# A change to a kernel

A Trainium2 kernel in raw Bass. Each change is traced through the code before it is run; then its result is given, and at the end why.

## The inputs

From the reference program:

~~~python
kernel_name = 'mk_xattn_ffn_d2_seqx_r4_4afe63'
~~~

The reference program's inputs, by name, type and shape:

~~~text
x: float32 [16, 128, 512]
ctx_1024: float32 [16, 128, 256]
fside_BxSx2_0: float32 [16, 128, 2]
L0_xattn_Wq: float32 [512, 2048]
L0_xattn_Wk: float32 [256, 2048]
L0_xattn_Wv: float32 [256, 2048]
L0_xattn_Wo: float32 [2048, 512]
L0_xattn_gq: float32 [128]
L0_xattn_gk: float32 [128]
L0_ffn_W1: float32 [1024, 512]
L0_ffn_b1: float32 [1024]
L0_ffn_W2: float32 [1024, 1024]
L0_ffn_b2: float32 [1024]
L0_ffn_W3: float32 [512, 1024]
L0_ffn_b3: float32 [512]
L1_xattn_Wq: float32 [512, 512]
L1_xattn_Wkv: float32 [256, 1024]
L1_xattn_Wout: float32 [512, 512]
L1_xattn_bout: float32 [512]
L1_ffn_W_q: float32 [512, 128]
L1_ffn_keys: float32 [2, 64, 64]
L1_ffn_down_embed: float32 [1024, 512]
L1_ffn_up_embed: float32 [1024, 512]
L1_ffn_gate_w: float32 [512, 2048]
L1_ffn_up_w: float32 [512, 2048]
L1_ffn_down_w: float32 [2048, 512]
~~~

## The kernel

This version passes the check below. Parts that the changes do not touch are left out, as marked.

~~~python
from contextlib import ExitStack
import concourse.bass as bass
from concourse import mybir
ALU = mybir.AluOpType
ACT = mybir.ActivationFunctionType
AX = mybir.AxisListType
F32 = mybir.dt.float32
F32R = mybir.dt.float32r
I32 = mybir.dt.int32
U32 = mybir.dt.uint32
P = 128
T = 2048
NB = 16
DM = 512
KD = DM // P
# ... lines 16 to 21 left out
def spots_of(start, text):
    words = text.split()
    out, at = {}, int(1024 * start)
    for name, kb in zip(words[::2], words[1::2]):
        out[name] = at
        at += int(1024 * float(kb))
    return out
# ... lines 29 to 31 left out
def product(pe, out, pairs, first=True, last=True):
    terms = [t for a, b in pairs for t in part_products(a, b)]
    for n, (st, mv) in enumerate(terms):
        mm = pe.matmul(out, st, mv, start=first and n == 0, stop=last and n == len(terms) - 1)
    return mm
def rsqrt_steps(dve, then, out, v, t_a):
    then(dve.tensor_scalar(out.bitcast(I32), v.bitcast(I32), -0.5, float(RSQRT_MAGIC), ALU.mult, ALU.add))
    for n in range(3):
        then(dve.tensor_tensor(t_a, out, out, ALU.mult))
        then(dve.scalar_tensor_tensor(t_a, t_a, -0.5, v, ALU.mult, ALU.mult))
        last = dve.scalar_tensor_tensor(out, t_a, 1.5, out, ALU.add, ALU.mult)
# ... lines 43 to 45 left out
def norm_statistics(dve, then, tiles, x, bn, mv, ln, ln_t):
    for b in range(tiles.start, tiles.stop):
        stats = dve.bn_stats(bn[:, b, :], x[:, b, :])
    then(stats)
    for b in range(tiles.start, tiles.stop):
        stats = dve.bn_aggr(mv[:, b, :], bn[:, b, :])
    then(stats)
# ... lines 53 to 59 stand in the diff
    PIECES_OF_X = (slice(0, 1), slice(1, 2), slice(2, 4), slice(4, 8), slice(8, 12), slice(12, NB))
    spots = spots_of(0, """wq0_hi 8 wq0_lo 8 wq1_hi 8 wq1_lo 8 wk0_hi 4 wk0_lo 4 wk1_hi 4 wk1_lo 4 wv0_hi 4 wv0_lo 4
# ... lines 62 to 68 stand in the diff
        return place(name, shape, dtype, spots[name])
    def parts(name, shape):
        return sb(name + "_hi", shape, F32R), sb(name + "_lo", shape, F32R)
    wqp = [parts(f"wq{g}", [P, KD, G * D]) for g in range(2)]
    wkp = [parts(f"wk{g}", [P, KC, G * D]) for g in range(2)]
    wvp = [parts(f"wv{g}", [P, KC, G * D]) for g in range(2)]
    wop = [parts(f"wo{g}", [P, G, DM]) for g in range(2)]
    stage = [sb(f"stage{i}", [P, 2048], F32) for i in range(3)]
    xres = sb("xres", [P, NB, DM], F32)
    x_in = sb("x_in", [P, DM], F32)
    xn = sb("xn", [P, DM], F32)
    xTp = parts("xT", [P, KD, P])
# ... lines 81 to 88 left out
    prob = [sb(f"prob{g}", [P, G, P], F32) for g in range(2)]
    pT_sb = [sb(f"pT_sb{g}", [P, G * P], F32) for g in range(2)]
# ... lines 91 to 99 stand in the diff
    constants = sb("constants", [P, 3, 2 * G], F32)
# ... lines 101 to 107 stand in the diff
        mixed oT_hi oT_lo""".split()]
    PIECES = ("wq0", "wq1", "wk0", "wk1", "wv0", "wv1", "wo0", "wo1")
    names += [f"{n}_{what}" for n in PIECES for what in ("hi", "cut")]
    S = {n: sem("a_" + n) for n in names}
    def at(n, s):
        return S[n], s + 1
    def there(s):
        return not isinstance(s, int) or 0 <= s < STEPS
    def flat(w):
        return w[:].rearrange("p k w -> p (k w)")
    HOME = {"wq": wqp, "wk": wkp, "wv": wvp, "wo": wop}
    DONE_BY = {"wq0": "q_made0", "wq1": "q_made1", "wk0": "k_made0", "wk1": "k_made1", "wv0": "v_made0", "wv1": "v_made1",
                "wo0": "y_begun", "wo1": "y_ready"}
    def later_tiles(first):
        return xres[:].rearrange("p b d -> p (b d)")[:, first * DM:(first + 4) * DM]
    LANDS = ({"wq0": stage[0][:], "wk": stage[1][:], "wv": stage[2][:], "wq1": later_tiles(4), "wo0": later_tiles(8),
# ... lines 124 to 137 left out
    def split_hi(act, n, h):
# ... lines 139 to 141 left out
        act.activation(home(n, 0), staged(n, h), ACT.Copy).then_inc(S[f"{n}_hi"], 1)
    def split_lo(engine, n, h):
        engine.wait_ge(S[f"{n}_hi"], h + 1)
        engine.tensor_tensor(home(n, 1), staged(n, h), home(n, 0), ALU.subtract).then_inc(S[f"{n}_cut"], 1)
# ... lines 146 to 149 left out
    def all_steps(engine, step, **in_first_half):
        for s in range(FIRST, LOOP0):
            step(s, **in_first_half)
        with engine.Fori(LOOP0, END0) as s:
            step(s, **in_first_half)
        for s in range(END0, LOOP1):
            step(s)
        with engine.Fori(LOOP1, END1) as s:
            step(s)
        for s in range(END1, LAST):
            step(s)
    def sync(sp, ahead):
        x_tiles = x.rearrange("(b p) d -> p b d", p=P)
# ... lines 163 to 173 stand in the diff
            row = sp.snap(((s + NB) % NB) * P)
            sp.dma_start(ctx_in[:], ctxT[:, :, bass.ds(row, P)]).then_inc(S["ctx_loaded"], 16)
        def store(s):
            row, col = sp.snap((s - NB) * P), sp.snap((s - NB) * DM)
            sp.wait_ge(S["y_added"], s + 1)
            sp.dma_start(x1[bass.ds(row, P), :], xres[:].rearrange("p b d -> p (b d)")[:, bass.ds(col, DM)]).then_inc(S["stored"], 16)
        def step(s, second_half=True, storing=True):
            now = s if isinstance(s, int) else None
            if now == FIRST:
                load_res(0)
                load_ctx(0)
                sp.dma_start(ident[:], ident_in).then_inc(S["ident_loaded"], 16)
                load_res(1)
# ... lines 187 to 194 stand in the diff
                store(s - 1)
            if now is not None and AHEAD_FROM <= now < STEPS - 1:
# ... lines 197 to 202 stand in the diff
                    load_res(i)
        for s in range(FIRST, LOOP0):
            step(s, second_half=False, storing=False)
# ... lines 206 to 212 stand in the diff
            step(s)
    def gpsimd(pool, ahead):
        def fetch(n, h, after=()):
            q, k, v, o = (w[h].rearrange("(k p) w -> p k w", p=P) for w in (wq, wk, wv, wo))
            src = {"wq0": q[:, :, 0:G * D], "wq1": q[:, :, G * D:W], "wv": v, "wk": k, "wo0": o[:, 0:G], "wo1": o[:, G:2 * G]}[n]
# ... lines 218 to 220 left out
        def split_ctx(s):
            pool.wait_ge(*at("ctx_hi", s))
            pool.tensor_tensor(ctxp[1][:], ctx_in[:], ctxp[0][:], ALU.subtract).then_inc(S["ctx_split"], 1)
# ... lines 224 to 230 left out
        def root(s):
            pool.wait_ge(*at("stats_ready", s))
            pool.tensor_tensor(ln_t[:], mv[:, 1:2], constants[:, 2, 0:1], ALU.add).then_inc(S["ln_eps"], 1)
            pool.wait_ge(*at("ln_eps", s))
            pool.tensor_tensor(mv[:, 1:2], ln_t[:], constants[:, 1, 0:1], ALU.pow).then_inc(S["ln_ready"], 1)
        def step(s, roots=False):
            now = s if isinstance(s, int) else None
            if now == FIRST:
                for n in ("wq0", "wk", "wq1", "wv", "wo0", "wo1"):
                    fetch(n, 0)
                for i, value in enumerate((D * EPS, -0.5, EPS)):
                    pool.memset(constants[:, i, :], value).then_inc(S["set"], 1)
                pool.wait_ge(S["set"], 3)
                root(0)
                split_ctx(0)
                root(1)
            if there(s):
                means(s, 0)
            if now is not None and AHEAD_FROM < now < STEPS:
                ahead["gpsimd"](pool, now)
            if now == NB - 1:
                split_lo(pool, "wq0", 1)
                fetch("wq1", 1, after=[("wq0", 2)])
                split_lo(pool, "wv0", 1)
            if there(s):
                means(s, 1)
            if now != FIRST and there(s + 1):
                split_ctx(s + 1)
            if roots and now != FIRST:
                root(s + 2)
            if now == 0:
                fetch("wq0", 1, after=[("wq0", 1)])
                fetch("wv", 1, after=[("wk0", 1), ("wk1", 1)])
                fetch("wk", 1, after=[("wv0", 1), ("wv1", 1)])
            if now == NB - 1:
                fetch("wo0", 1, after=[("wk0", 2), ("wk1", 2)])
                fetch("wo1", 1, after=[("wq1", 2)])
        all_steps(pool, step, roots=True)
    def tensor(pe, ahead):
        def turn(out_bank, src, what):
            for j in range(4):
                t = pe.transpose(bank[out_bank][:, j * P:(j + 1) * P], src[:, j * P:(j + 1) * P], ident[:])
            t.then_inc(S[what], 1)
        def turn_x(s):
            if isinstance(s, int) and s == 0:
                pe.wait_ge(S["ident_loaded"], 16)
            pe.wait_ge(*at("xn_ready", s))
            turn(2, xn, "xT_turned")
        def queries(s, g):
            if g == 0:
                pe.wait_ge(*at("xT_lo", s))
            new_weights(pe, s, f"wq{g}")
            pairs = [((xTp[0][:, k, :], xTp[1][:, k, :]), (wqp[g][0][:, k, :], wqp[g][1][:, k, :])) for k in range(KD)]
            product(pe, bank[(7, 3)[g]][:], pairs).then_inc(S[f"q_made{g}"], 1)
        def keys(s, g):
            if isinstance(s, int) and s == 0 and g == 0:
                pe.wait_ge(*at("ctx_split", 0))
            new_weights(pe, s, f"wk{g}")
            pairs = [((ctxp[0][:, k, :], ctxp[1][:, k, :]), (wkp[g][0][:, k, :], wkp[g][1][:, k, :])) for k in range(KC)]
            product(pe, bank[(4, 5)[g]][:], pairs).then_inc(S[f"k_made{g}"], 1)
        def values(s, g):
            if g == 0:
                pe.wait_ge(*at("ctx_split", s))
# ... lines 294 to 297 left out
            new_weights(pe, s, f"wv{g}")
# ... lines 299 to 321 left out
        def turn_p(s, g):
# ... lines 323 to 325 left out
            turn((0, 3)[g], flat(prob[g]), f"p_turned{g}")
# ... lines 327 to 334 left out
        def output(s, g):
            pe.wait_ge(*at(f"oT_lo{g}", s))
            new_weights(pe, s, f"wo{g}")
# ... lines 338 to 348 stand in the diff
                if now == STEPS:
                    ahead["hidden1"](pe, 0, 2)
# ... lines 351 to 390 left out
                ahead["turn_x"](pe, 0, 1)
            if there(s):
# ... lines 393 to 405 stand in the diff
                act.wait_ge(*at("v_made1", s - 1))
            act.activation(ctxp[0][:], ctx_in[:], ACT.Copy).then_inc(S["ctx_hi"], 1)
# ... lines 408 to 418 left out
        def copy_v(s, g):
            act.wait_ge(*at(f"v_made{g}", s))
            act.activation(v_sb[g][:], bank[(6, 3)[g]][:], ACT.Copy).then_inc(S[f"v_copied{g}"], 1)
        def copy_qT(s, g):
            act.wait_ge(*at(f"q_turned{g}", s))
            act.activation(qT_sb[g][:], bank[(1, 0)[g]][:], ACT.Copy).then_inc(S[f"qT_copied{g}"], 1)
# ... lines 425 to 429 left out
                                   accum_out=den[g][:, 0, j:j + 1])
            a.then_inc(S[f"exped{g}"], 1)
# ... lines 432 to 438 stand in the diff
            if there(s) and now != 0:
                copy_v(s, 0)
# ... lines 441 to 462 left out
                split_hi(act, "wv0", 1)
            if now == FIRST:
# ... lines 465 to 471 stand in the diff
            if there(s):
                square_q(s, 1)
# ... lines 474 to 497 left out
            if now == STEPS - 2:
                ahead["split_x_hi"](act, 0, 1)
# ... lines 500 to 506 stand in the diff
            chain[0] = chain[0] + 1
            ins.then_inc(S["s_turn"], 1)
            dve.wait_ge(S["s_turn"], chain[0])
        def statistics(s):
            if isinstance(s, int):
                for i in {0: (0,), 1: (1,), 2: (2,), 4: (3, 4, 5)}.get(s, ()):
                    dve.wait_ge(S[f"xres_loaded{i}"], 16)
            if isinstance(s, int) and s == 1:
# ... lines 515 to 537 stand in the diff
        def norm_k(s, g):
            dve.wait_ge(*at(f"rms_ready{g}", s))
            dve.tensor_tensor(k_sb[g][:].rearrange("p (h d) -> p h d", h=G),
                              bank[(4, 5)[g]][:].rearrange("p (h d) -> p h d", h=G),
                              rms[g][:, 0, G:2 * G].unsqueeze(2).to_broadcast([P, G, D]), ALU.mult
                              ).then_inc(S[f"k_normed{g}"], 1)
        def copy_kT(s, g):
            dve.wait_ge(*at(f"k_turned{g}", s))
            dve.tensor_scalar(kT_sb[g][:], bank[(6, 1)[g]][:], gqk[:, 2:3], None, ALU.mult).then_inc(S[f"kT_copied{g}"], 1)
        def maxima(s, g):
# ... lines 548 to 550 left out
            dve.scalar_tensor_tensor(mx[g][:, 1, :], mx[g][:, 0, :], -1.0, rms[g][:, 0, 0:G], ALU.mult, ALU.mult
                                     ).then_inc(S[f"bias_ready{g}"], 1)
        def normalise(s, g):
            dve.wait_ge(*at(f"exped{g}", s))
            then(dve.reciprocal(den[g][:, 1, :], den[g][:, 0, :]))
            dve.tensor_tensor(prob[g][:], prob[g][:], den[g][:, 1, :].unsqueeze(2).to_broadcast([P, G, P]),
                              ALU.mult).then_inc(S[f"normed{g}"], 1)
# ... lines 558 to 560 left out
        def split_o(s, g):
            dve.wait_ge(*at(f"oT_hi{g}", s))
            dve.tensor_tensor(flat(oTp[g][1]), bank[(0, 6)[g]][:], flat(oTp[g][0]), ALU.subtract).then_inc(S[f"oT_lo{g}"], 1)
        def add_y(s):
            dve.wait_ge(*at("y_ready", s))
            r = xres[:].rearrange("p b d -> p (b d)")[:, bass.ds((s % NB) * DM, DM)]
            dve.tensor_tensor(r, r, bank[0][:], ALU.add).then_inc(S["y_added"], 1)
        def step(s, first_half=False):
            now = s if isinstance(s, int) else None
            dve.sem_clear(S["s_turn"])
            chain[0] = 0
            if there(s - 1):
# ... lines 573 to 580 stand in the diff
                split_lo(dve, "wv0", 0)
                split_lo(dve, "wv1", 0)
# ... lines 583 to 610 left out
            if now == STEPS - 1:
                ahead["layer_norm"](dve, 0, 2)
# ... lines 613 to 622 left out
            if now == STEPS - 1:
                ahead["split_x_lo"](dve, 0, 2)
                ahead["layer_norm"](dve, 0, 3)
# ... lines 626 to 632 stand in the diff
            if there(s):
                copy_kT(s, 0)
# ... lines 635 to 652 left out
            if now == FIRST:
                dve.wait_ge(S["g_loaded"], 32)
# ... lines 655 to 660 left out
        all_steps(dve, step, first_half=True)
    return S, {"sync": sync, "gpsimd": gpsimd, "tensor": tensor, "scalar": scalar, "vector": vector}
def l0_ffn(place, sem, bank, ident, A, x1, w1, b1, w2, b2, w3, b3, x2):
    HID = 1024
    KH = HID // P
    CH = 512
    NC, TPC = T // CH, CH // P
# ... lines 668 to 670 left out
    spots = spots_of(0, "xT_hi 8 xT_lo 8 h1_hi 16 h1_lo 16 " + " ".join(f"w2{n}_hi 4 w2{n}_lo 4" for n in range(6))
# ... lines 672 to 674 left out
    def sb(name, shape, dtype):
        return place("f_" + name, shape, dtype, spots[name])
# ... lines 677 to 682 left out
    x_in = [sb(f"x_in{i}", [P, DM], F32) for i in range(2)]
    res = [sb(f"res{i}", [P, DM], F32) for i in range(2)]
    xTp = parts("xT", [P, KD, CH])
# ... lines 686 to 690 left out
    bn = sb("bn", [P, 6], F32)
    mv = sb("mv", [P, 2, 2], F32)
# ... lines 693 to 697 left out
    S = {n: sem("f_" + n) for n in names}
# ... lines 699 to 726 left out
    def split_hi(act, i):
# ... lines 728 to 730 left out
        act.activation(home(i, 0), raw(i), ACT.Copy).then_inc(S["w_hi"], 1)
    def split_lo(pool, i):
        pool.wait_ge(S["w_hi"], i + 1)
        pool.tensor_tensor(home(i, 1), raw(i), home(i, 0), ALU.subtract).then_inc(S["w_cut"], 1)
    def load_x(sp, c, j):
        row = sp.snap((c * TPC + j) * P)
        if not (isinstance(c, int) and c == 0 and j < 2):
            sp.wait_ge(S["xT_turned"], tile_of(c, j) - 2)
        sp.dma_start(x_in[j % 2][:], x1[bass.ds(row, P), :]).then_inc(S[f"x_loaded{j % 2}"], 16)
# ... lines 740 to 745 left out
    def loads_ahead(sp, s):
        if s == AHEAD_FROM:
            sp.wait_ge(A["stored"], 16 * 8)
            fetch(sp, 0)
            fetch(sp, 1)
        if s == AHEAD_FROM + 3:
            sp.wait_ge(A["stored"], 16 * 11)
# ... lines 753 to 761 left out
    def sync(sp, ahead):
        def load_res(c, j, first=False, last=False):
            row = sp.snap((c * TPC + j) * P)
            if last and j >= 2:
                sp.wait_ge(S["xT_turned"], tile_of(c, j))
            elif not (first and j < 2):
                sp.wait_ge(S[f"stored{j % 2}"], 16 * (2 * c + j // 2))
            there, _ = kept_there(c, j, last)
            sp.dma_start(kept_in(j, last)[:], x1[bass.ds(row, P), :]).then_inc(there, 16)
        def store(c, j, last=False):
            row = sp.snap((c * TPC + j) * P)
            sp.wait_ge(S["y_added"], tile_of(c, j))
            sp.dma_start(x2[bass.ds(row, P), :], kept_in(j, last)[:]).then_inc(S[f"stored{j % 2}"], 16)
        def step(c, first=False):
            load_res(c, 0, first)
            load_res(c, 1, first)
            for j in range(TPC):
                load_x(sp, c + 1, j)
            for j in range(TPC):
                store(c, j)
                if j + 2 < TPC:
                    load_res(c, j + 2, first)
        sp.wait_ge(A["stored"], 16 * NB)
        sp.dma_start(b3r[:], b3).then_inc(S["b3_loaded"], 16)
        step(0, first=True)
# ... lines 787 to 795 left out
        for i in range(2):
            sp.wait_ge(S[f"stored{i}"], 16 * 2 * NC)
    def root(pool, c, j):
        pool.wait_ge(S["stats_ready"], tile_of(c, j))
        pool.tensor_tensor(rooted[:, j % 2:j % 2 + 1], mv[:, j % 2, 1:2], constants[:, 0:1], ALU.add).then_inc(S["eps_added"], 1)
        pool.wait_ge(S["eps_added"], tile_of(c, j))
        pool.tensor_tensor(mv[:, j % 2, 1:2], rooted[:, j % 2:j % 2 + 1], constants[:, 1:2], ALU.pow).then_inc(S["ln_ready"], 1)
    def gpsimd_ahead(pool, s):
        if s == AHEAD_FROM + 1:
            pool.memset(constants[:, 0:1], EPS).then_inc(S["set"], 1)
            pool.memset(constants[:, 1:2], -0.5).then_inc(S["set"], 1)
# ... lines 807 to 810 left out
        if s == 2 * NB - 4:
            pool.wait_ge(S["set"], 2)
# ... lines 813 to 823 left out
        def step(c, first=False, last=False):
            if not first:
                add_bias(c - 1, 2)
                add_bias(c - 1, 3)
            add_bias(c, 0, last)
            add_bias(c, 1, last)
            if not last and not first:
                for j in range(TPC):
                    root(pool, c + 1, j)
# ... lines 833 to 840 left out
        step(0, first=True)
# ... lines 842 to 848 left out
    def turn_x(pe, c, j):
        pe.wait_ge(S["xn_ready"], tile_of(c, j))
        if not (isinstance(c, int) and c == 0 and j < 2):
            pe.wait_ge(S["xT_lo"], tile_of(c, j) - 2)
        for k in range(KD):
            t = pe.transpose(tile_bank(c, j)[:, k * P:(k + 1) * P], x_in[j % 2][:, k * P:(k + 1) * P], ident[:])
        t.then_inc(S["xT_turned"], 1)
    def hidden1(pe, c, m):
# ... lines 857 to 859 left out
        if m == 0:
            pe.wait_ge(S["xT_lo"], tile_of(c, TPC - 1))
# ... lines 862 to 890 left out
        def step(c, first=False, last=False):
            for m in range(BEGUN if first else 0, KH):
                hidden1(pe, c, m)
            for m in range(KH):
                hidden2(c, m, first)
                if m > 0:
                    output(c, m - 1, first)
                if not last and m in (2, 6):
                    turn_x(pe, c + 1, m // 2 - 1)
                    turn_x(pe, c + 1, m // 2)
                if last:
                    ahead["tensor"](pe, m)
            output(c, KH - 1, first)
        step(0, first=True)
# ... lines 905 to 907 left out
    def split_x_hi(act, c, j):
        act.wait_ge(S["xT_turned"], tile_of(c, j))
        out = xTp[0][:, :, j * P:(j + 1) * P]
        act.activation(out, tile_bank(c, j).rearrange("p (k t) -> p k t", k=KD), ACT.Copy).then_inc(S["xT_hi"], 1)
    def hidden_hi(act, c, layer, m):
        if isinstance(c, int) and c == 0 and m == 0:
            if layer == 0:
                act.wait_ge(S["b12_loaded"], 32)
            else:
                act.wait_ge(A["stored"], 16 * NB)
# ... lines 918 to 925 left out
        def step(c, first=False, last=False):
            for m in range(4 if first else 0, KH):
                hidden_hi(act, c, 0, m)
                if first:
                    for i in SLOTS.get((0, m), ()):
                        split_hi(act, i)
                if last:
                    ahead["scalar"](act, 0, m)
            for m in range(KH):
                hidden_hi(act, c, 1, m)
                if first:
                    for i in SLOTS.get((1, m), ()):
                        split_hi(act, i)
                if last:
                    ahead["scalar"](act, 1, m)
                if not last and m in (2, 6):
                    split_x_hi(act, c + 1, m // 2 - 1)
                    split_x_hi(act, c + 1, m // 2)
        step(0, first=True)
# ... lines 945 to 948 left out
    def statistics(dve, c, j):
        dve.wait_ge(S[f"x_loaded{j % 2}"], 16 * (2 * c + j // 2 + 1))
        if not (isinstance(c, int) and c == 0 and j == 0):
            dve.wait_ge(S["stats_ready"], tile_of(c, j) - 1)
        dve.bn_stats(bn[:], x_in[j % 2][:]).then_inc(S["s_turn"], 1)
        chain[0] = chain[0] + 1
        dve.wait_ge(S["s_turn"], chain[0])
        dve.bn_aggr(mv[:, j % 2, :], bn[:]).then_inc(S["stats_ready"], 1)
    def layer_norm(dve, c, j):
        dve.wait_ge(S["ln_ready"], tile_of(c, j))
        dve.tensor_scalar(x_in[j % 2][:], x_in[j % 2][:], mv[:, j % 2, 0:1], mv[:, j % 2, 1:2], ALU.subtract, ALU.mult
                          ).then_inc(S["xn_ready"], 1)
    def split_x_lo(dve, c, j):
        dve.wait_ge(S["xT_hi"], tile_of(c, j))
        hi, lo = (p[:, :, j * P:(j + 1) * P] for p in xTp)
        dve.tensor_tensor(lo, tile_bank(c, j).rearrange("p (k t) -> p k t", k=KD), hi, ALU.subtract).then_inc(S["xT_lo"], 1)
    def hidden_lo(dve, c, layer, m):
# ... lines 966 to 972 left out
        dve.tensor_tensor(lo, relu[m % 2][:], hi, ALU.subtract).then_inc(S["h_lo"], 1)
# ... lines 974 to 978 left out
        def step(c, first=False, last=False):
            dve.sem_clear(S["s_turn"])
            chain[0] = 0
            for m in range(5 if first else 0, KH):
                hidden_lo(dve, c, 0, m)
                if not first and 2 <= m < 2 + TPC:
                    add_y(c - 1, m - 2)
                if last:
                    ahead["vector"](dve, 0, m)
            for m in range(KH):
                if not last and m in (0, 4):
                    statistics(dve, c + 1, m // 2)
                    statistics(dve, c + 1, m // 2 + 1)
                if not last and m in (1, 5):
                    layer_norm(dve, c + 1, m // 2)
                    layer_norm(dve, c + 1, m // 2 + 1)
                hidden_lo(dve, c, 1, m)
                if not last and m in (2, 6):
                    split_x_lo(dve, c + 1, m // 2 - 1)
                    split_x_lo(dve, c + 1, m // 2)
                if last:
                    ahead["vector"](dve, 1, m)
        step(0, first=True)
# ... lines 1002 to 1022 left out
def l1_attention(place, sem, bank, score_banks, ident, over, x2, ctxT, pos, wq, wkv, wo, bo, wr, keys_in, x3):
# ... lines 1024 to 1028 left out
    spots = spots_of(0, """xn 2 xT_hi 2 xT_lo 2 ctx_in 1 ctx_hi 1 ctx_lo 1 qk0 2 qk1 2 rotA0 2 sin2 1 qkT0 4 qkT1 4 v 4 wo_hi 8 wo_lo 8
# ... lines 1030 to 1035 left out
    def sb(name, shape, dtype):
        return place("l_" + name, shape, dtype, spots[name])
# ... lines 1038 to 1041 left out
    xn, bor = (sb(n, [P, DM], F32) for n in ("xn", "bo"))
    x_all = sb("x_all", [P, NB, DM], F32)
    xTp = parts("xT", [P, KD, P])
# ... lines 1045 to 1062 left out
    bn, mv = sb("bn", [P, 6], F32), sb("mv", [P, 2], F32)
    ln_t = sb("ln_t", [P, 1], F32)
# ... lines 1065 to 1082 left out
    S = {n: sem("l_" + n) for n in loads + ["cleared"] + names}
# ... lines 1084 to 1086 left out
    def at(n, s):
        return S[n], s + 1
    def there(s):
        return not isinstance(s, int) or 0 <= s < NB
# ... lines 1091 to 1093 left out
    def all_steps(engine, step):
        for s in range(EVEN):
            step(s)
        with engine.Fori(EVEN, UNEVEN) as s:
            step(s)
        for s in range(UNEVEN, NB):
            step(s)
    def load_x(sp, i):
        tiles = TILES[i]
        sp.dma_start(x_all[:, tiles, :], x2.rearrange("(b p) d -> p b d", p=P)[:, tiles, :]).then_inc(S[f"x_loaded{i}"], 16)
    def load_ctx(sp, s):
        if not (isinstance(s, int) and s == 0):
            sp.wait_ge(*at("ctx_lo", s - 1))
        row = sp.snap(s * P)
        sp.dma_start(ctx_in[:], ctxT[:, :, bass.ds(row, P)]).then_inc(S["ctx_loaded"], 16)
    def load_weights(sp, n):
        if n > 0:
            sp.wait_ge(S["w_cut"], n)
        sp.dma_start(stage[:], (wq, wkv, wo)[n].rearrange("(k p) w -> p k w", p=P)).then_inc(S["w_staged"], 16)
# ... lines 1113 to 1131 left out
    def sync(sp, ahead):
        def store(s):
            row = sp.snap(s * P)
            sp.wait_ge(*at("y_added", s))
            sp.dma_start(x3[bass.ds(row, P), :], x_of(s)).then_inc(S["stored"], 16)
        def step(s):
            if there(s + 2):
                load_ctx(sp, s + 2)
            if there(s - 1):
                store(s - 1)
            if isinstance(s, int) and s == NB - 3:
                sp.wait_ge(*at("q_made", NB - 1))
                ahead["first_load"](sp)
# ... lines 1145 to 1151 left out
        pool.tensor_tensor(ln_t[:], mv[:, 1:2], constants[:, 0:1], ALU.add).then_inc(S["ln_eps"], 1)
        pool.wait_ge(*at("ln_eps", s))
        pool.tensor_tensor(mv[:, 1:2], ln_t[:], constants[:, 1:2], ALU.pow).then_inc(S["ln_ready"], 1)
# ... lines 1155 to 1205 left out
        def step(s):
            if there(s + 1):
                split_ctx(pool, s + 1)
            if there(s + 1) and not (isinstance(s, int) and s == 0):
                by_cosine(pool, s + 1, 0)
            if there(s - 1):
                split_o(pool, s - 1)
            if there(s + 1):
                by_cosine(pool, s + 1, 1)
            if there(s + 2):
                add_bias(pool, s + 2)
            if there(s + 4):
                root(pool, s + 4)
            if there(s - 1):
                root_y(pool, s - 1)
            if isinstance(s, int) and s == 0:
                cut_wo()
            if isinstance(s, int) and s == UNEVEN + 1:
                cut_wr()
# ... lines 1225 to 1394 left out
        def step(s):
            if there(s + 1) and not (isinstance(s, int) and s == 0):
                keys(pe, s + 1)
            if there(s):
                turn_m(pe, s, 1)
                score_shifted(pe, s, 0)
            if there(s - 1):
                output(pe, s - 1)
            if there(s + 1):
                turn_q(pe, s + 1, 0)
            if turned_here(s - 2):
                turn_y(pe, s - 2)
            if isinstance(s, int) and s == NB - 1:
                turn_y(pe, SHORT)
            if there(s):
                score_shifted(pe, s, 1)
            if isinstance(s, int) and s == NB - 1:
                turn_y(pe, SHORT + 1)
                route_queries(pe, 0)
            if there(s + 1):
                turn_k(pe, s + 1, 0)
            no_queries = isinstance(s, int) and s == NB - 2
            if there(s + 2):
                queries(pe, s + 2)
            if no_queries:
                turn_q(pe, s + 1, 1)
                turn_k(pe, s + 1, 1)
            if there(s + 1):
                score(pe, s + 1, 0)
                if not no_queries:
                    turn_k(pe, s + 1, 1)
            if there(s):
                sum_up(pe, s)
            if there(s + 1):
                if not no_queries:
                    turn_q(pe, s + 1, 1)
                values(pe, s + 1)
                turn_m(pe, s + 1, 0)
                score(pe, s + 1, 1)
            if there(s):
                mix(pe, s)
            if there(s + 3):
                turn_x(pe, s + 3)
# ... lines 1438 to 1460 left out
    def ctx_hi(act, s):
# ... lines 1462 to 1538 left out
        def step(s):
            if there(s - 1):
                o_hi(act, s - 1)
            if isinstance(s, int) and s == NB - 1:
                act.wait_ge(*at("v_made", NB - 1))
                ahead["scalar"](act, 0)
            if there(s + 1) and not (isinstance(s, int) and s == 0):
                copy_qk(act, s + 1, 1)
            if there(s):
                exps(act, s, 0)
                maxima_in(act, s, 1)
            if there(s + 1):
                turned_in(act, s + 1, 0, 0)
            if turned_here(s - 2):
                y_hi(act, s - 2)
            if isinstance(s, int) and s == NB - 1:
                y_hi(act, SHORT)
            if there(s):
                exps(act, s, 1)
            if isinstance(s, int) and s == NB - 1:
                y_hi(act, SHORT + 1)
            if there(s + 1):
                turned_in(act, s + 1, 1, 0)
                turned_in(act, s + 1, 1, 1)
            if there(s + 2):
                copy_qk(act, s + 2, 0)
            if there(s + 1):
                turned_in(act, s + 1, 0, 1)
                maxima_in(act, s + 1, 0)
            if there(s + 2):
                ctx_hi(act, s + 2)
            if there(s + 1):
                copy_v(act, s + 1)
            if there(s + 3):
                x_hi(act, s + 3)
            if isinstance(s, int) and s == UNEVEN:
                cut_wr()
# ... lines 1576 to 1595 left out
    def then(dve, ins):
        chain[0] = chain[0] + 1
        ins.then_inc(S["s_turn"], 1)
        dve.wait_ge(S["s_turn"], chain[0])
# ... lines 1600 to 1608 left out
        for part in TWO_PI:
# ... lines 1610 to 1631 left out
    def layer_norm(dve, s):
        if there(s - 1):
            dve.wait_ge(*at("xT_turned", s - 1))
        dve.wait_ge(*at("ln_ready", s))
        dve.tensor_scalar(xn[:], x_of(s), mv[:, 0:1], mv[:, 1:2], ALU.subtract, ALU.mult).then_inc(S["xn_ready"], 1)
# ... lines 1637 to 1641 left out
    def x_lo(dve, s):
        dve.wait_ge(*at("xT_hi", s))
        hi, lo = (p[:].rearrange("p k t -> p (k t)") for p in xTp)
        dve.tensor_tensor(lo, bank[x_bank(s)][:], hi, ALU.subtract).then_inc(S["xT_lo"], 1)
# ... lines 1646 to 1667 left out
    def normalise(dve, s):
# ... lines 1669 to 1672 left out
        dve.tensor_tensor(o_sb[:], bank[7][:], rden[:], ALU.mult).then_inc(S["o_ready"], 1)
# ... lines 1674 to 1686 left out
    def layer_norm_y(dve, t):
        before = t - 2 if isinstance(t, int) and t > SHORT else t - 1
# ... lines 1689 to 1691 left out
        dve.tensor_scalar(yn_of(t)[:], x_of(t), mv_y[:, 0:1], mv_y[:, 1:2], ALU.subtract, ALU.mult).then_inc(S["yn_ready"], 1)
# ... lines 1693 to 1804 left out
INTER, J, CH = 2048, 2, 512
PAIRS, NC, TPC = INTER // (J * P), T // CH, CH // P
W = J * P
NG, ND = KD * W, J * DM
def l1_mlp_experts(place, sem, bank, before, x3, table, gate, up, down, iota, out):
    TOP, NE, SLOTS, PER = 8, 1024, 6, 2
# ... lines 1811 to 1814 left out
    spots = spots_of(96, "stage 12 up0 4 hi0 12 gate0 4") | spots_of(28, "down0 4 down1 4 prod1_hi 2 prod1_lo 2 x_in0 2 x_in1 2")
# ... lines 1816 to 1819 left out
    def sb(name, shape, dtype):
        return place("m_" + name, shape, dtype, spots[name])
# ... lines 1822 to 1826 left out
    x_in = [sb(f"x_in{i}", [P, DM], F32) for i in range(2)]
# ... lines 1828 to 1831 left out
    where = sb("place", [P, 4, 2, TOP], U32)
# ... lines 1833 to 1835 left out
    which = sb("which", [P, 4, TOP], U32)
# ... lines 1837 to 1840 left out
    row = sb("row", [P, NB, TOP], U32)
# ... lines 1842 to 1847 left out
    y, ln, r = before["y"], before["ln"], before["r"]
# ... lines 1849 to 1851 left out
    S = {n: sem("m_" + n) for n in names}
# ... lines 1853 to 1882 left out
    def sync(sp):
        def load_x(t):
            if t >= 2:
                sp.wait_ge(S["dotted"], (t - 1) * TOP // PER)
            sp.dma_start(x_in[t % 2][:], x3[t * P:(t + 1) * P, :]).then_inc(S[f"x_loaded{t % 2}"], 16)
        load_weights(sp, 1)
        sp.wait_ge(S["stored"], 16 * NB)
# ... lines 1890 to 1899 left out
        for t in range(NB):
            sp.wait_ge(S["y_added"], TPC * (PAIRS - 1) * NC + t + 1)
            sp.wait_ge(S["spent"], (t + 1) * TOP // PER)
            sp.dma_start(out[t * P:(t + 1) * P, :], y[:, t, :]).then_inc(S["stored"], 16)
        sp.wait_ge(S["stored"], 2 * 16 * NB)
# ... lines 1905 to 1932 left out
        def step(n, c, slot, previous):
            gate_and_up(pe, n, c, slot, 0)
            down(n - 1, previous, J - 1)
            gate_and_up(pe, n, c, slot, 1)
            down(n, slot, 0)
# ... lines 1938 to 1954 left out
    def cut_first(act, part):
        cols = slice(2 * NG * part, 2 * NG + ND * part)
        act.wait_ge(S["w_staged"], 48)
        act.activation(hi[0][:, cols], stage[:, cols], ACT.Copy).then_inc(S["w_hi"], 1)
    def gates(act, n, j):
# ... lines 1960 to 1964 left out
        act.activation(prodp[j][0][:], gated[j][:], ACT.Copy).then_inc(S["prod_hi"], 1)
# ... lines 1966 to 1970 left out
    def scalar(act):
        def cut(pair):
# ... lines 1973 to 1975 left out
            act.activation(hi[pair % 2][:], stage[:], ACT.Copy).then_inc(S["w_hi"], 1)
# ... lines 1977 to 2013 left out
    def multiply(dve, n, j):
        dve.wait_ge(S["silu_ready"], J * n + j + 1)
        dve.wait_ge(S["up_made"], J * n + j + 1)
        dve.tensor_tensor(gated[j][:], gated[j][:], bank[2 * j + 1][:], ALU.mult).then_inc(S["prod_ready"], 1)
        dve.wait_ge(S["prod_hi"], J * n + j + 1)
        dve.tensor_tensor(prodp[j][1][:], gated[j][:], prodp[j][0][:], ALU.subtract).then_inc(S["prod_lo"], 1)
    def cut_lo(dve, pair, i):
        dve.wait_ge(S["w_hi"], pair + 2 if pair or i == 2 else 1)
        third = slice(i * NG, (i + 1) * NG)
        dve.tensor_tensor(lo[pair % 2][i][:], stage[:, third], hi[pair % 2][:, third], ALU.subtract).then_inc(S["w_cut"], 1)
# ... lines 2024 to 2033 left out
    def vector(dve):
        chain = [0]
        def then(ins):
            chain[0] = chain[0] + 1
            ins.then_inc(S["s_turn"], 1)
            dve.wait_ge(S["s_turn"], chain[0])
# ... lines 2040 to 2083 left out
        def dots(g):
            t = tile_of(g)
            dve.wait_ge(S[f"x_loaded{t % 2}"], 16 * (t // 2 + 1))
# ... lines 2087 to 2109 left out
        for n in range(STEPS):
            dve.sem_clear(S["s_turn"])
            chain[0] = 0
            for j in range(J):
                if n:
                    multiply(dve, n, j)
                if j == 0 and n:
                    if n == 1:
                        dve.wait_ge(S["stored"], 16 * NB)
# ... lines 2119 to 2143 left out
    return out
def build(nc, a, out):
# ... lines 2146 to 2151 stand in the diff
            stage_sems.append(nc.alloc_semaphore(name=name))
            return stage_sems[-1]
# ... lines 2154 to 2158 left out
        bank = [four_banks[:, 512 * i:512 * (i + 1)] for i in range(4)]
        bank += [top.enter_context(nc.psum_tensor(f"bank{i}", [P, 512], F32))[:] for i in range(4, 8)]
        ident = top.enter_context(nc.sbuf_tensor("ident", [P, P], F32))
        base = nc.sbuf_base
# ... lines 2163 to 2169 stand in the diff
        for s in free:
            nc.release_semaphore(s)
            stage_sems.remove(s)
        known, ahead2, programs2 = l1_attention(place, sem, bank, four_banks[:], ident, over, x2, a["ctxT"], a["pos"], a["wq1"], a["wkv"],
                                         a["wo1"], a["bo"], a["wr"], a["keys"], x3)
        ahead3, programs3 = l1_mlp_experts(place, sem, bank, known, x3, a["table"], a["gate"], a["up"], a["down"], a["iota"], out)
# ... lines 2176 to 2249 left out
~~~

## The check

Each version is built for the chip and then run in the instruction-level simulator with its race detector on. The run must end, and the outputs must be finite and agree with the reference within bounds. A version can fail by a data race, a semaphore race, a deadlock, NaN or inf, wrong values, a read of memory that it has not written, or a refusal by the build. The simulator fills memory that was never written with NaN and refuses most reads of bytes that still belong to an earlier tile.

## Change 1, to the kernel above

~~~diff
--- before.py
+++ after.py
@@ -53,7 +53,7 @@
     dve.tensor_copy(ln[:, tiles, 0], mv[:, tiles, 0])
     then(dve.tensor_scalar(ln_t[:, 0, tiles], mv[:, tiles, 1], EPS, None, ALU.add))
     then(rsqrt_steps(dve, then, ln[:, tiles, 1], ln_t[:, 0, tiles], ln_t[:, 1, tiles]))
-def l0_attention(place, sem, bank, ident, ident_in, x, ctxT, wq, wk, wv, wo, gq, gk, x1):
+def l0_attention(place, sem, bank, ident, ident_in, x, ctxT, wq, wk, wv, wo, gq, gk, kept_xT, x1):
     H, D, HALF, G = 16, 128, 8, 4
     W = HALF * D
     STEPS = 2 * NB
@@ -62,7 +62,7 @@
         wv1_hi 4 wv1_lo 4 wo0_hi 8 wo0_lo 8 wo1_hi 8 wo1_lo 8 stage0 8 stage1 8 stage2 8 xres 32 x_in 2 xn 2 xT_hi 2 xT_lo 2
         ctx_in 1 ctx_hi 1 ctx_lo 1 k_sb0 2 k_sb1 2 v_sb0 2 v_sb1 2 qT_sb0 2 qT_sb1 2 kT_sb0 2 kT_sb1 2 junk0 2 junk1 2
         prob0 2 prob1 2 pT_sb0 2 pT_sb1 2 oT0_hi 2 oT0_lo 2 oT1_hi 2 oT1_lo 2""")
-    spots |= spots_of(199, """bn .03125 mv .03125 ln .125 ln_t .03125 ln_now .03125 gqk .03125 ssq0 .03125 ssq1 .03125 rms0 .09375
+    spots |= spots_of(199, """bn .03125 mv .03125 ln_t .03125 gqk .03125 ssq0 .03125 ssq1 .03125 rms0 .09375
         rms1 .09375 constants .09375 mx0 .03125 mx1 .03125 den0 .03125 den1 .03125""")
     spots |= spots_of(200, "q_sb0 2 q_sb1 2")
     def sb(name, shape, dtype):
@@ -91,9 +91,7 @@
     oTp = [parts(f"oT{g}", [P, G, P]) for g in range(2)]
     bn = sb("bn", [P, 6], F32)
     mv = sb("mv", [P, 2], F32)
-    ln = sb("ln", [P, NB, 2], F32)
     ln_t = sb("ln_t", [P, 1], F32)
-    ln_now = sb("ln_now", [P, 2], F32)
     gqk = sb("gqk", [P, 3], F32)
     ssq = [sb(f"ssq{g}", [P, 2, G], F32) for g in range(2)]
     rms = [sb(f"rms{g}", [P, 3, 2 * G], F32) for g in range(2)]
@@ -101,7 +99,7 @@
     mx = [sb(f"mx{g}", [P, 2, G], F32) for g in range(2)]
     den = [sb(f"den{g}", [P, 2, G], F32) for g in range(2)]
     names = """ident_loaded x_loaded ctx_loaded xres_loaded0 xres_loaded1 xres_loaded2 xres_loaded3 xres_loaded4 xres_loaded5
-        g_loaded stats_ready ln_eps ln_ready xn_ready xT_turned xT_hi xT_lo ctx_hi ctx_split set eps_added0 eps_added1 stored
+        g_loaded xT_stored stats_ready ln_eps ln_ready xn_ready xT_turned xT_hi xT_lo ctx_hi ctx_split set eps_added0 eps_added1 stored
         s_turn y_begun y_ready y_added wq0_staged wv_staged wk_staged wq1_staged wo0_staged wo1_staged""".split()
     names += [f"{n}{g}" for g in range(2) for n in """q_made k_made v_made q_copied v_copied q_squared k_squared
         rms_ready k_normed q_turned k_turned qT_copied kT_copied scored bias_ready exped normed p_turned pT_copied
@@ -163,11 +161,18 @@
         def load_res(i):
             tiles = PIECES_OF_X[i]
             sp.dma_start(xres[:, tiles, :], x_tiles[:, tiles, :]).then_inc(S[f"xres_loaded{i}"], 16)
-        def load_x(s):
-            row = sp.snap((s - NB) * P)
+        def store_xT(s):
+            sp.wait_ge(*at("xT_hi", s))
+            sp.wait_ge(*at("xT_lo", s))
+            for part in range(2):
+                sp.dma_start(kept_xT[part][bass.ds(sp.snap(s * P), P), :], flat(xTp[part]).bitcast(F32)).then_inc(S["xT_stored"], 16)
+        def load_xT(s):
             if not (isinstance(s, int) and s == NB):
-                sp.wait_ge(*at("xn_ready", s - 1))
-            sp.dma_start(x_in[:], x[bass.ds(row, P), :]).then_inc(S["x_loaded"], 16)
+                sp.wait_ge(*at("xT_hi", s - 1))
+                sp.wait_ge(*at("xT_lo", s - 1))
+            for part in range(2):
+                row = sp.snap((s - NB) * P)
+                sp.dma_start((x_in, xn)[part][:], kept_xT[part][bass.ds(row, P), :]).then_inc(S["x_loaded"], 16)
         def load_ctx(s):
             if there(s - 1):
                 sp.wait_ge(*at("ctx_split", s - 1))
@@ -187,8 +192,12 @@
                 sp.dma_start(gqk[:, 0:1], gq).then_inc(S["g_loaded"], 16)
                 sp.dma_start(gqk[:, 1:2], gk).then_inc(S["g_loaded"], 16)
                 load_res(2)
-            if second_half and there(s + 2):
-                load_x(s + 2)
+            if now == NB - 1:
+                sp.wait_ge(S["xT_stored"], 32 * NB)
+                sp.wait_ge(*at("xT_turned", NB - 1))
+                load_xT(NB)
+            if second_half and there(s + 1) and now != NB - 1:
+                load_xT(s + 1)
             if now == STEPS - 1:
                 ahead["loads"](sp, now)
             if storing:
@@ -197,6 +206,8 @@
                 ahead["loads"](sp, now)
             if there(s + 2):
                 load_ctx(s + 2)
+            if not second_half and there(s + 1) and now != NB - 1:
+                store_xT(s + 1)
             if now == 0:
                 for i, n in ((3, "wq1"), (4, "wo0"), (5, "wo1")):
                     sp.wait_ge(S[f"{n}_cut"], 1)
@@ -206,7 +217,7 @@
         with sp.Fori(LOOP0, END0) as s:
             step(s, second_half=False, storing=False)
         for s in range(END0, LOOP1):
-            step(s, storing=s > NB)
+            step(s, second_half=s >= NB, storing=s > NB)
         with sp.Fori(LOOP1, END1) as s:
             step(s)
         for s in range(END1, LAST):
@@ -338,11 +349,11 @@
             pairs = [((oTp[g][0][:, j, :], oTp[g][1][:, j, :]), (wop[g][0][:, j, :], wop[g][1][:, j, :])) for j in range(G)]
             mm = product(pe, bank[0][:], pairs, first=g == 0, last=g == 1)
             mm.then_inc(S[("y_begun", "y_ready")[g]], 1)
-        def step(s):
+        def step(s, first_half=False):
             now = s if isinstance(s, int) else None
             if there(s):
                 keys(s, 0)
-            if there(s + 1):
+            if there(s + 1) and (first_half or now == NB - 2):
                 turn_x(s + 1)
             if there(s - 1):
                 output(s - 1, 0)
@@ -393,13 +404,17 @@
                 mix(s, 0)
             if now == STEPS - 1:
                 ahead["hidden1"](pe, 0, 1)
-        all_steps(pe, step)
+        all_steps(pe, step, first_half=True)
     def scalar(act, ahead):
-        def split_xT(s):
-            act.wait_ge(*at("xT_turned", s))
+        def split_xT(s, first_half):
+            if first_half:
+                act.wait_ge(*at("xT_turned", s))
+            else:
+                act.wait_ge(S["x_loaded"], 32 * (s - NB + 1))
             if there(s - 1):
                 act.wait_ge(*at("q_made1", s - 1))
-            act.activation(flat(xTp[0]), bank[2][:], ACT.Copy).then_inc(S["xT_hi"], 1)
+                act.wait_ge(S["xT_stored"], 32 * s if first_half else 32 * NB)
+            act.activation(flat(xTp[0]), bank[2][:] if first_half else x_in[:], ACT.Copy).then_inc(S["xT_hi"], 1)
         def split_ctx(s):
             act.wait_ge(S["ctx_loaded"], 16 * (s + 1))
             if there(s - 1):
@@ -432,7 +447,7 @@
         def split_o(s, g):
             act.wait_ge(*at(f"mixed{g}", s))
             act.activation(flat(oTp[g][0]), bank[(0, 6)[g]][:], ACT.Copy).then_inc(S[f"oT_hi{g}"], 1)
-        def step(s):
+        def step(s, first_half=False):
             now = s if isinstance(s, int) else None
             if there(s - 1):
                 split_o(s - 1, 0)
@@ -465,7 +480,7 @@
                 split_ctx(0)
                 split_hi(act, "wq0", 0)
             if there(s + 1):
-                split_xT(s + 1)
+                split_xT(s + 1, first_half or now == NB - 2)
             if now == FIRST:
                 for n in ("wk0", "wk1", "wq1", "wv0", "wv1"):
                     split_hi(act, n, 0)
@@ -500,7 +515,7 @@
             if now == STEPS - 1:
                 ahead["hidden_hi"](act, 0, 0, 0)
                 ahead["split_hi"](act, 5)
-        all_steps(act, step)
+        all_steps(act, step, first_half=True)
     def vector(dve, ahead):
         chain = [0]
         def then(ins):
@@ -515,23 +530,20 @@
                 dve.wait_ge(*at("xn_ready", 0))
             then(dve.bn_stats(bn[:], xres[:].rearrange("p b d -> p (b d)")[:, bass.ds(s * DM, DM)]))
             dve.bn_aggr(mv[:], bn[:]).then_inc(S["stats_ready"], 1)
-        def layer_norm(s, first_half):
+        def layer_norm(s):
             if there(s - 1):
                 dve.wait_ge(*at("xT_turned", s - 1))
-            kept = ln[:].rearrange("p b c -> p (b c)")[:, bass.ds((s % NB) * 2, 2)]
+            dve.wait_ge(*at("ln_ready", s))
+            dve.tensor_scalar(xn[:], xres[:].rearrange("p b d -> p (b d)")[:, bass.ds(s * DM, DM)], mv[:, 0:1], mv[:, 1:2],
+                              ALU.subtract, ALU.mult).then_inc(S["xn_ready"], 1)
+        def split_xT(s, first_half):
             if first_half:
-                dve.wait_ge(*at("ln_ready", s))
-                dve.tensor_copy(kept, mv[:])
-                dve.tensor_scalar(xn[:], xres[:].rearrange("p b d -> p (b d)")[:, bass.ds(s * DM, DM)], mv[:, 0:1], mv[:, 1:2],
-                                  ALU.subtract, ALU.mult).then_inc(S["xn_ready"], 1)
+                dve.wait_ge(*at("xT_hi", s))
+                dve.tensor_tensor(flat(xTp[1]), bank[2][:], flat(xTp[0]), ALU.subtract).then_inc(S["xT_lo"], 1)
             else:
-                dve.wait_ge(S["x_loaded"], 16 * (s - NB + 1))
-                then(dve.tensor_copy(ln_now[:], kept))
-                dve.tensor_scalar(xn[:], x_in[:], ln_now[:, 0:1], ln_now[:, 1:2], ALU.subtract, ALU.mult
-                                  ).then_inc(S["xn_ready"], 1)
-        def split_xT(s):
-            dve.wait_ge(*at("xT_hi", s))
-            dve.tensor_tensor(flat(xTp[1]), bank[2][:], flat(xTp[0]), ALU.subtract).then_inc(S["xT_lo"], 1)
+                dve.wait_ge(S["x_loaded"], 32 * (s - NB + 1))
+                dve.wait_ge(*at("q_made1", s - 1))
+                dve.tensor_copy(flat(xTp[1]), xn[:]).then_inc(S["xT_lo"], 1)
         def copy_q(s, g):
             dve.wait_ge(*at(f"q_made{g}", s))
             dve.tensor_copy(q_sb[g][:], bank[(7, 3)[g]][:]).then_inc(S[f"q_copied{g}"], 1)
@@ -573,8 +585,8 @@
                 maxima(s - 1, 1)
             if now == FIRST:
                 statistics(0)
-            if there(s + 1):
-                layer_norm(s + 1, first_half or now == NB - 2)
+            if there(s + 1) and (first_half or now == NB - 2):
+                layer_norm(s + 1)
             if now == FIRST:
                 statistics(1)
             if now == 0:
@@ -626,7 +638,7 @@
             if now == FIRST:
                 split_lo(dve, "wq0", 0)
             if there(s + 1):
-                split_xT(s + 1)
+                split_xT(s + 1, first_half or now == NB - 2)
             if now == FIRST:
                 for n in ("wk0", "wk1", "wq1"):
                     split_lo(dve, n, 0)
@@ -2146,6 +2158,7 @@
     x1 = nc.dram_tensor("x1", (T, DM), F32).ap()
     x2 = nc.dram_tensor("x2", (T, DM), F32).ap()
     x3 = nc.dram_tensor("x3", (T, DM), F32).ap()
+    kept_xT = nc.dram_tensor("kept_xT", (2, T, DM), F32).ap()
     with ExitStack() as top:
         stage_sems = []
         def sem(name):
@@ -2163,7 +2176,7 @@
         def place(name, shape, dtype, spot):
             return nc.alloc_sbuf_tensor_at(name, shape, dtype, offset=base + spot)
         done, programs0 = l0_attention(place, sem, bank, ident, a["ident"], a["x"], a["ctxT"], a["wq0"], a["wk0"], a["wv0"], a["wo0"],
-                                       a["gq"], a["gk"], x1)
+                                       a["gq"], a["gk"], kept_xT, x1)
         over, ahead1, programs1 = l0_ffn(place, sem, bank, ident, done, x1, a["w1"], a["b1"], a["w2"], a["b2"], a["w3"], a["b3"], x2)
         free = [s for n, s in done.items() if not n.rstrip("012345").endswith(("loaded", "staged", "stored"))]
         over["semaphores"] = ranges_of([s.num for s in free])
~~~

### Trace

1. Hunks in order.
- The signature of `l0_attention` gains `kept_xT`. Tiles `ln` and `ln_now` go. Semaphore `xT_stored` comes.
- sync: `load_x` becomes `store_xT` and `load_xT`, through `x_in` and `xn`. The `second_half` flag of the middle range changes.
- tensor: `turn_x` (bank 2) now runs in the first half only.
- scalar: `split_xT` reads bank 2 or `x_in`.
- vector: `layer_norm` is first half only, and `split_xT` reads bank 2 or `xn`.
- build: DRAM tensor `kept_xT` of (2, T, DM) is made and passed on.

2. Does the middle range start at 14? The old code called `load_x(s + 2)` there with row `(s - NB) * P`. A start below 14 gives a negative row, and one above 14 skips tile 16. The flag `now == NB - 2` agrees with 14. So `store_xT(s + 1)` runs for s = -1..14, tiles 0..15. Each tile adds 32, so `xT_stored` ends at 512, exactly `32 * NB`.

3. Turns: tensor runs `turn_x(s + 1)` for s = -1..14, so `xT_turned` reaches 16. At s = 15 sync waits for `at("xT_turned", 15)`, which is 16. `xn_ready` also has 16 increments, matching the 16 turns. Both later trips and the ends of the loops need no further turn.

4. Shapes and types: `flat(xTp[part]).bitcast(F32)` is [128, 512], and so is the DRAM slice. Source and destination are both F32, so the sync queue performs no cast. The load returns the same layout to `x_in` and `xn`, 2 KiB per partition each. Every row of `kept_xT` is written before the wait for 512 ends, so no unwritten DRAM is read. The high part is already rounded to F32R, and copying it back keeps the value; the low part likewise.

5. Can first-half stores race with the next split? For s = 5, scalar waits for `q_made1` 5 and `xT_stored >= 160`, the stores of tiles 0..4. Store 5 needs `xT_hi` 6 and cannot help reach 160. Vector writes the low half after `xT_hi` 6, hence after those stores too. The partial-completion hazard for several DMAs on one semaphore does not arise, because the full issued total is awaited.

6. Does the new sync wait close a cycle? At FIRST, `load_ctx(1)` waits for `ctx_split` 1, which gpsimd gives at FIRST, and then `store_xT(0)` waits for `xT_hi` and `xT_lo` 1. At step 0, `store_xT(1)` precedes the later `load_res` calls, but vector first needs those pieces in `statistics(4)`. In a middle step, scalar's `split_xT(s + 1)` needs the stores of tile s, issued in sync step s-1. That in turn needs `ctx_split` for tile s and `xT_lo` for tile s, both work of step s-1. No printed line makes those depend on scalar's step s. The question closes on those counts.

7. Handover at 15: `load_xT(NB)` skips the reuse waits. `x_in` has no earlier user in this attention code under its own name. `xn` was last read by the turn of tile 15, covered by `xT_turned` 16. Scalar and vector wait for `x_loaded` 32, the only two DMAs issued so far. Vector does not wait for the stores itself, but the load was issued only after `xT_stored` 512, so its write of `xTp[1]` follows the store reads.

8. A later trip, s = 17: sync at step 16 calls `load_xT(17)` after `xT_hi` 17 and `xT_lo` 17, so both readers of tile 16 have finished. Then `x_loaded` reaches 64, the value both engines await. The last call is s + 1 = 31, and `x_loaded` ends at 512. Vector also gained `at("q_made1", s - 1)`; it protects the old low part from overwrite.

9. Who tells tensor that the high part is ready? `queries` has only `pe.wait_ge(*at("xT_lo", s))`. In the first half, vector's increment follows its wait for `xT_hi`. In the second half, vector goes straight from `x_loaded` to `tensor_copy`, so `xT_lo` 17 can arrive while scalar still copies `x_in` to `xTp[0]`. The direct order is lost.

10. Can another chain restore it? In scalar's step, `square_q(s, 1)` follows `split_xT(s + 1)`. The second head group's squares feed the gpsimd means, and `norm_k(s, 1)` waits for `rms_ready1`. Its turned keys are work of tensor in the same step. If tensor issues `queries(s + 1, 0)` after consuming `k_normed1`, or after a `qT_copied` that scalar issues later than `split_xT`, the high part is ordered. The place of `queries` in tensor's step falls in left-out lines 351 to 390, and scalar's in 474 to 497. The printed lines do not decide it.

11. Hints on the placement: vector does `copy_kT(s, 0)` after `split_xT(s + 1)`, so score work of tile s comes after the splits of tile s+1. Scalar's `square_q(s, 1)` likewise follows. Queries of tile s+1 placed after the scores of tile s would be covered by scalar's later copies. This is plausible but not shown.

12. Removed work: the attention's own turns and splits no longer use bank 2 in the second half, which removes conflicts. `chain` loses one `then` in each step that handled a tile of the second half, and it is counted at trace time with `dve.sem_clear`, so it stays consistent. `xT_stored` ends in "stored", so the `free` filter keeps it from release. The tile tables shrink, so space is no concern. Waits of the next stage on `xn_ready` or `xT_turned`, if any, are in left-out lines.

13. Weighing: counts, values, DRAM order and buffer reuse close. The riskiest new access is tensor's read of `xTp[0]` from tile 16 on, whose only printed guard is `xT_lo`. The scalar chain through `square_q(s, 1)` and the means probably orders it, though that rests on the placement of `queries`. A pass is slightly favoured, with a data race on `xTp[0]` as the alternative.

Verdict before the run: it passes the check (chance of passing: 57 in 100).

### Result

The version failed with a data race.

~~~text
RaceCondition: Single-core race (core 0)
READ(xT_hi_71) without proper synchronization with prior op WRITE(xT_hi_71) which is Activation instruction #507, but this READ is only synchronized with Activation instructions through #501.
Prior Instruction I-9016 : ACT Activation wait:S[a_xT_stored]>=512 out=[dt.float32r@xT_hi_71_set:[[512, 128], [1, 512]]] in=[dt.float32@x_in_69_set:[[512, 128], [1, 512]], 0, 1, 0] func=ActivationFunctionType.Copy  update:S[a_xT_hi]++1
Current Instruction I-2790 :  PE Matmult wait:S[a_wq0_cut]>=2 out=[dt.float32@bank7_set:[[512, 128], [1, 512]]] in=[dt.float32r@wq0_hi_49_set:[[2048, 128], [1, 512]], dt.float32r@xT_hi_71_set:[[512, 128], [1, 128]]] start_tensor_calc=True stop_tensor_calc=False tile_size=(128, 128) tile_position=(0, 0) 
~~~

## Trying a fix

Step 9 found this fault. The Matmult's wait on `a_wq0_cut` for 2 places it at tile 16; its unsynchronised read is of `xT_hi_71`, Activation #507's output. A wait for `xT_hi` in vector's second-half branch makes `xT_lo` cover both halves again for every reader.

~~~diff
--- before.py
+++ after.py
@@ -543,4 +543,5 @@
             else:
                 dve.wait_ge(S["x_loaded"], 32 * (s - NB + 1))
+                dve.wait_ge(*at("xT_hi", s))
                 dve.wait_ge(*at("q_made1", s - 1))
                 dve.tensor_copy(flat(xTp[1]), xn[:]).then_inc(S["xT_lo"], 1)
~~~

`queries(s, 0)` waits for `xT_lo` s + 1, which now follows `xT_hi` s + 1. Scalar's split needs only the load, `q_made1` of tile s - 1 and the stores, so the wait closes no printed cycle, and the next `xT_hi` increment follows `q_made1` of tile s. What stays open is whether left-out code leaned on the removed `xn_ready` and `xT_turned` increments, or on the earlier contents of `x_in`. That leaves a moderate risk. Chance of passing: 75 in 100.

The patched version passed the check.

The run confirms that the race is gone and that the added wait closes no cycle; the patched version was not run on a chip. It cures the fault with more order than needed: VectorE's copy of `xn` into the low half needs nothing from the high half, so the overlap of the two copies is given up. A wait for `xT_hi` in `queries` should keep it. That `a_wq0_cut` marks tile 16 rests on the left-out `new_weights`.

## Why change 1 failed

A wait on one engine's semaphore covers another engine's write only if the first engine waited for that write, directly or through a chain of other waits, before its increment. Before the change, VectorE's subtraction waited for `xT_hi`, so `xT_lo` stood for both halves. The rule comes from the code and the message; the Trainium skill's overview adds that engines run in parallel unless a semaphore orders them. A chip could therefore multiply an old or half-written high part. That is not run.

The trace in hindsight. Step 9 found the lost order. Steps 10, 11 and 13 then set it aside on the thought that a chain through `square_q(s, 1)` and the means "probably orders it". No printed wait of PE was shown to follow the new ACT write. Step 10 itself said that the printed lines did not decide it, so the pass had no closing line. Step 11's first hint is also too wide: `copy_kT(s, 0)` follows only VectorE's own `split_xT(s + 1)`, which in the second half of the failing version says nothing of ScalarE's.

The diff confines the one wait that tied `xT_lo` to the high half to the first half. The waits on `xT_hi` in `store_xT` and `load_xT` do not cover the new high half: `store_xT` runs in the first half only, and `load_xT` waits at most for tile s - 1.

Step 8 read the added `q_made1` wait rightly as protection of the old low half, but that wait orders a past read and says nothing of the new high half.

To carry over. When a change removes one producer's wait on another, look at every consumer that waited only for the later of the two, and find the wait, direct or through a chain of other waits, that now covers the earlier one. If that chain would run through lines that are not shown, the order stays open.
